# A change to a kernel

A Trainium2 kernel in Tile for eight cores. Each change is traced through the code before it is run; then its result is given, and at the end why.

## The inputs

From the reference program:

~~~python
kernel_name = 'mk_decoder_preln_d1_seqx_r8_5b6403'
~~~

The reference program's inputs, by name, type and shape, before any split over the cores:

~~~text
x: bfloat16 [32, 128, 128]
ctx_1024: bfloat16 [32, 77, 128]
L0_attn_Wq: bfloat16 [128, 128]
L0_attn_bq: bfloat16 [128]
L0_attn_Wk: bfloat16 [128, 128]
L0_attn_bk: bfloat16 [128]
L0_attn_Wv: bfloat16 [128, 128]
L0_attn_bv: bfloat16 [128]
L0_attn_Wp: bfloat16 [128, 128]
L0_attn_bp: bfloat16 [128]
L0_xattn_Wq: bfloat16 [128, 128]
L0_xattn_bq: bfloat16 [128]
L0_xattn_Wk: bfloat16 [128, 128]
L0_xattn_bk: bfloat16 [128]
L0_xattn_Wv: bfloat16 [128, 128]
L0_xattn_bv: bfloat16 [128]
L0_xattn_Wo: bfloat16 [128, 128]
L0_xattn_bo: bfloat16 [128]
L0_ffn_Wg: bfloat16 [128, 8]
L0_ffn_bg: bfloat16 [8]
L0_ffn_W1: bfloat16 [8, 128, 512]
L0_ffn_b1: bfloat16 [8, 512]
L0_ffn_W2: bfloat16 [8, 512, 128]
L0_ffn_b2: bfloat16 [8, 128]
L0_ffn_gamma: bfloat16 [128]
L0_ffn_beta: bfloat16 [128]
~~~

## The kernel

This version passes the check below.

~~~python
import numpy as np
import ml_dtypes
from contextlib import ExitStack
from concourse import bass, mybir
from concourse.libnrt import (
    PhysicalAddress,
    get_dma_mask_from_physical,
    logical_to_physical_core_id,
)
BF = mybir.dt.bfloat16
F32 = mybir.dt.float32
ACT = mybir.ActivationFunctionType
OP = mybir.AluOpType
AX = mybir.AxisListType
ET = mybir.EngineType
SHARD = ("core_a", "core_b", "hbm")
PSUM = bass.MemoryType.PSUM
NK = 77
VW = 56
SC = float(1.0 / np.sqrt(8.0))
def input_shard_spec():
    return {"x": (SHARD, None, None), "ctx_1024": (SHARD, None, None)}
def _consts():
    d = np.arange(128)
    inv = 1.0 / 10000.0 ** (np.arange(0, 8, 2, dtype=np.float32) / 8)
    fr = np.arange(128, dtype=np.float32)[None, :] * inv[(d % 8) // 2][:, None]
    cos = np.cos(fr)
    sin = np.sin(fr) * np.where(d % 2 == 0, -1.0, 1.0)[:, None]
    f32 = np.concatenate([cos, sin], axis=1).astype(np.float32)
    mask = np.zeros((128, 4, 128), np.float32)
    for j in range(4):
        mask[(d % 32) // 8 == j, j, :] = 1.0
    bf = np.concatenate([np.eye(128, dtype=np.float32), mask.reshape(128, 512)], axis=1)
    return f32, bf.astype(ml_dtypes.bfloat16)
def kernel(tc, ins, outs):
    nc = tc.nc
    out = outs[0]
    f32c, bfc = _consts()
    d_f32 = nc.inline_tensor(f32c, name="c_f32")
    d_bf = nc.inline_tensor(bfc, name="c_bf")
    P = lambda s: "L0_" + s
    with ExitStack() as ctx:
        cpool = ctx.enter_context(tc.tile_pool(name="const", bufs=1))
        wk = ctx.enter_context(tc.tile_pool(name="work", bufs=2))
        hp = ctx.enter_context(tc.tile_pool(name="hid", bufs=3))
        ps_s = ctx.enter_context(tc.tile_pool(name="ps_s", bufs=2, space=PSUM))
        ps_m = ctx.enter_context(tc.tile_pool(name="ps_m", bufs=3, space=PSUM))
        ps_w = ctx.enter_context(tc.tile_pool(name="ps_w", bufs=1, space=PSUM))
        ctx.enter_context(tc.manual_schedule())
        def ct(name, shape, dt=BF):
            return cpool.tile(shape, dt, name=name)
        def mps(shape, dt=F32):
            return ps_m.tile(shape, dt, name="mp", tag="mp")
        sp = nc.sync
        xb = ct("xb", [128, 4, 128])
        cb = ct("cb", [128, 640])
        cf = ct("cf", [128, 256], F32)
        ident = cb[:, 0:128]
        mask4 = cb[:, 128:640].rearrange("p (j t) -> p j t", j=4)
        cosT, sinT = cf[:, 0:128], cf[:, 128:256]
        ones = ct("ones", [128, 256])
        nc.vector.memset(ones[:], 1.0)
        nhalf = ct("nhalf", [128, 2], F32)
        nc.vector.memset(nhalf[:], -0.5)
        eps = ct("eps", [128, 1], F32)
        nc.vector.memset(eps[:], 1e-5)
        rows = ct("rows", [128, 10, 128])
        BQ, BK, BQS, BKS, BV, BP, CQ, CK, CV, CO = range(10)
        nc.gpsimd.memset(rows[:], 0.0)
        xv = ins["x"][:, :, :].rearrange("b t d -> t b d")
        sp.dma_start(out=xb[:, 0:2, :], in_=xv[:, 0:2, :])
        sp.dma_start(out=xb[:, 2:4, :], in_=xv[:, 2:4, :])
        sp.dma_start(out=cb[:], in_=d_bf[:, :])
        def loadw(name, key, eng=sp):
            t = ct(name, [128, 128])
            eng.dma_start(out=t[:], in_=ins[P(key)][:, :])
            return t
        def loadrow(i, key, eng=sp):
            eng.dma_start(out=rows[0:1, i, :], in_=ins[P(key)][None, :])
        wq = loadw("wq", "attn_Wq")
        wkk = loadw("wk", "attn_Wk")
        loadrow(BQ, "attn_bq")
        loadrow(BK, "attn_bk")
        sp.dma_start(out=cf[:], in_=d_f32[:, :])
        wv = loadw("wv", "attn_Wv")
        loadrow(BV, "attn_bv")
        cx = ct("cx", [NK, 4, 128])
        sp.dma_start(out=cx[:], in_=ins["ctx_1024"][:, :, :].rearrange("b k d -> k b d"))
        w2r = ct("w2r", [128, 4, 128])
        WK2, WV2, WQ2, WO2 = range(4)
        def loadx(i, key):
            sp.dma_start(out=w2r[:, i, :], in_=ins[P("xattn_" + key)][:, :])
        loadx(WK2, "Wk")
        loadx(WV2, "Wv")
        loadx(WQ2, "Wq")
        loadx(WO2, "Wo")
        loadrow(CK, "xattn_bk")
        loadrow(CV, "xattn_bv")
        wp = loadw("wp", "attn_Wp")
        loadrow(BP, "attn_bp")
        loadrow(CQ, "xattn_bq")
        loadrow(CO, "xattn_bo")
        xp = ct("xp", [128, 2, 2, 128])
        for p in range(2):
            sp.dma_start(
                out=xp[:, p],
                in_=ins["x"][2 * p : 2 * p + 2, :, :].flatten().rearrange("(t i d) -> t i d", i=2, d=128),
            )
        w1 = ct("w1", [128, 8, 512])
        wl = ct("wl", [128, 8, 512])
        wg = ct("wg", [128, 8])
        wgl = ct("wgl", [128, 8])
        w2 = ct("w2", [128, 8, 4, 128])
        b2 = ct("b2", [128, 2, 128])
        gam = ct("gam", [128, 128])
        bet = ct("bet", [128, 128])
        nc.gpsimd.memset(b2[:], 0.0)
        W1 = ins[P("ffn_W1")]
        sp.dma_start(out=wg[0:127, :], in_=ins[P("ffn_Wg")][0:127, :])
        sp.dma_start(out=wg[127:128, :], in_=ins[P("ffn_bg")][None, :])
        sp.dma_start(out=wgl[:], in_=ins[P("ffn_Wg")][127:128, :].to_broadcast([128, 8]))
        sp.dma_start(out=w1[0:127, :, :], in_=W1[:, 0:127, :].rearrange("e d h -> d e h"))
        sp.dma_start(out=w1[127:128, :, :], in_=ins[P("ffn_b1")][:, :].unsqueeze(0))
        sp.dma_start(
            out=wl[:], in_=W1[:, 127:128, :].rearrange("e o h -> o e h").to_broadcast([128, 8, 512])
        )
        sp.dma_start(
            out=w2[:], in_=ins[P("ffn_W2")][:, :, :].rearrange("e (c p) d -> p e c d", p=128)
        )
        for b in range(2):
            sp.dma_start(out=b2[8 * b : 8 * b + 8, b, :], in_=ins[P("ffn_b2")][:, :])
        sp.dma_start(out=gam[:], in_=ins[P("ffn_gamma")][None, :].to_broadcast([128, 128]))
        sp.dma_start(out=bet[:], in_=ins[P("ffn_beta")][None, :].to_broadcast([128, 128]))
        onesp = ct("onesp", [128, VW])
        nc.gpsimd.memset(onesp[:], 0.0)
        nc.gpsimd.memset(onesp[:, 24:32], 1.0)
        va = ct("va", [128, 4, 16, VW])
        vx = ct("vx", [NK, 4, 16, VW])
        for p in range(2):
            nc.vector.memset(va[:, 2 * p : 2 * p + 2], 0.0)
        xhb = [ct(f"xhb{p}", [128, 2, 128]) for p in range(2)]
        cbb = [ct(f"cbb{p}", [128, 128]) for p in range(2)]
        every = [ct(f"every{p}", [128, 8, 2, 128]) for p in range(2)]
        wsw = ct("wsw", [128, 2, 128])
        def swap(copy, dst, src):
            o = dst.rearrange("p (c s) -> p c s", s=2)
            v = src.rearrange("p (c s) -> p c s", s=2)
            copy(out=o[:, :, 0], in_=v[:, :, 1])
            copy(out=o[:, :, 1], in_=v[:, :, 0])
        def ln_moments(srcs, mv=None):
            n = len(srcs)
            st = wk.tile([128, n, 6], F32, name="st", tag=f"st{n}")
            if mv is None:
                mv = wk.tile([128, n, 2], F32, name="mv", tag=f"mv{n}", bufs=4)
            for i, src in enumerate(srcs):
                nc.vector.bn_stats(out=st[:, i, :], in_=src)
            for i in range(n):
                nc.vector.bn_aggr(out=mv[:, i, :], in_=st[:, i, :])
            return mv
        def ln_stats(srcs, into=None):
            n = len(srcs)
            mv = ln_moments(srcs, into and into[0])
            ve = wk.tile([128, n], F32, name="ve", tag=f"ve{n}")
            nc.vector.tensor_scalar(
                out=ve[:].unsqueeze(2), in0=mv[:, :, 1:2], scalar1=1e-5, scalar2=None, op0=OP.add
            )
            rs = into[1] if into else wk.tile([128, n], F32, name="rs", tag=f"rs{n}", bufs=4)
            nc.gpsimd.tensor_tensor(out=rs[:], in0=ve[:], in1=nhalf[:, 0:n], op=OP.pow)
            return mv, rs
        def ln_apply(dst, src, mv, rs, i=0):
            nc.vector.tensor_scalar(
                out=dst,
                in0=src,
                scalar1=mv[:, i, 0:1],
                scalar2=rs[:, i : i + 1],
                op0=OP.subtract,
                op1=OP.mult,
            )
        flat = lambda t: t.rearrange("p b t -> p (b t)")
        pself = [[ct(f"ps{b}{h}", [128, 8, 128]) for h in range(2)] for b in range(4)]
        pcross = [[ct(f"pc{b}{h}", [NK, 8, 128]) for h in range(2)] for b in range(4)]
        xhT = [ct(f"xhT{p}", [128, 2, 128]) for p in range(2)]
        comb = [ct(f"comb{p}", [128, 2, 8], F32) for p in range(2)]
        acc = [ct(f"acc{p}", [128, 2, 128], F32) for p in range(2)]
        xbt = [ct(f"xbt{p}", [128, 2, 128], F32) for p in range(2)]
        xh = [ct(f"xh{p}", [128, 2, 128], F32) for p in range(2)]
        q2m = [ct(f"q2m{b}", [128, 4, 128]) for b in range(4)]
        xn = [ct(f"xn{p}", [128, 2, 128]) for p in range(2)]
        xt = [ct(f"xt{p}", [128, 2, 128]) for p in range(2)]
        n2 = [ct(f"n2{b}", [128, 128]) for b in range(4)]
        t2 = [ct(f"t2{b}", [128, 128]) for b in range(4)]
        qk = ct("qk", [128, 2, 512])
        qm = ct("qm", [128, 4, 4, 128])
        def ln1(p):
            src = [xb[:, 2 * p + b, :] for b in range(2)]
            mv = ln_moments(src)
            lv = wk.tile([128, 2], F32, name="lv", tag="lv")
            nc.scalar.activation(out=lv[:].unsqueeze(2), in_=mv[:, :, 1:2], func=ACT.Ln, bias=eps[:])
            rs = wk.tile([128, 2], F32, name="rs", tag="rs2", bufs=4)
            nc.scalar.activation(out=rs[:], in_=lv[:], func=ACT.Exp, scale=-0.5)
            sts1[p] = src, mv, rs
        def ln1_apply(p):
            src, mv, rs = sts1[p]
            for b in range(2):
                ln_apply(xn[p][:, b, :], src[b], mv, rs, b)
        def tr1(p):
            pt = mps([128, 2, 128], BF)
            for b in range(2):
                nc.tensor.transpose(pt[:, b, :], xn[p][:, b, :], ident)
            nc.scalar.copy(out=xt[p][:], in_=pt[:])
        def proj(p):
            if p == 0:
                pq = ps_s.tile([128, 4, 256], F32, name="pq", tag="s")
                qs = [pq[:, i, :] for i in range(4)]
                halves = [pq[:, 0:2, :], pq[:, 2:4, :]]
            else:
                halves = [mps([128, 2, 256]) for _ in range(2)]
                qs = [h[:, i, :] for h in halves for i in range(2)]
            for i, (w, r) in enumerate(
                ((wq[:], BQ), (wkk[:], BK), (wsw[:, 0, :], BQS), (wsw[:, 1, :], BKS))
            ):
                nc.tensor.matmul(qs[i], rows[:, r, :], ones[:], start=True, stop=False)
                nc.tensor.matmul(qs[i], w, flat(xt[p][:]), start=False, stop=True)
            return halves
        def rope(p, pq, bs):
            n = len(bs)
            sl = slice(128 * bs[0], 128 * bs[-1] + 128)
            ta = wk.tile([128, 2, n, 128], BF, name="ta", tag=f"ta{n}")
            tb = wk.tile([128, 2, n, 128], BF, name="tb", tag=f"tb{n}")
            for t, i, cs in ((ta, 0, cosT), (tb, 1, sinT)):
                nc.vector.tensor_tensor(
                    out=t[:],
                    in0=pq[i][:, :, sl].rearrange("p i (b t) -> p i b t", b=n),
                    in1=cs.unsqueeze(1).unsqueeze(1).to_broadcast([128, 2, n, 128]),
                    op=OP.mult,
                )
            nc.vector.tensor_tensor(
                out=qk[:, :, 256 * p + sl.start : 256 * p + sl.stop], in0=ta[:].rearrange("p i b t -> p i (b t)"),
                in1=tb[:].rearrange("p i b t -> p i (b t)"), op=OP.add,
            )
            for b in bs:
                nc.vector.tensor_tensor(
                    out=qm[:, 2 * p + b],
                    in0=qk[:, 0:1, 256 * p + 128 * b : 256 * p + 128 * b + 128].to_broadcast([128, 4, 128]),
                    in1=mask4,
                    op=OP.mult,
                )
        def vself(p):
            pv = mps([128, 2, 128])
            for b in range(2):
                nc.tensor.matmul(pv[:, b, :], ones[:, 0:128], rows[:, BV, :], start=True, stop=False)
                nc.tensor.matmul(pv[:, b, :], xt[p][:, b, :], wv[:], start=False, stop=True)
            for b in range(2):
                nc.scalar.copy(out=va[:, 2 * p + b, :, 24:32], in_=pv[:, b, :].rearrange("p (h d) -> p h d", d=8))
        stile = {}
        def smm(i, hf):
            b = i % 4
            if i < 4:
                n, keys, q = 128, qk[:, 1, 128 * b : 128 * b + 128], qm[:, b]
            else:
                n, keys, q = NK, kx[:, b, :], q2m[b][:]
            s = ps_s.tile([128, 2, 512], F32, name="s", tag="s")
            for gg in range(2):
                g = 2 * hf + gg
                nc.tensor.matmul(
                    s[0:n, gg, :],
                    keys[32 * g : 32 * g + 32, :],
                    q[32 * g : 32 * g + 32, :, :].rearrange("p j t -> p (j t)"),
                    start=True,
                    stop=True,
                )
            stile[i, hf] = (s, n)
        def sexp(i, hf):
            s, n = stile.pop((i, hf))
            nc.scalar.activation(
                out=(pself if i < 4 else pcross)[i % 4][hf][:].rearrange("p h t -> p (h t)"),
                in_=s[0:n].rearrange("p a t -> p (a t)"),
                func=ACT.Exp,
                scale=SC,
            )
        def values(po, n, probs, vals):
            for j in range(4):
                for g in range(4):
                    h = 4 * g + j
                    lo = 24 - 8 * j
                    nc.tensor.matmul(
                        po[32 * g : 32 * g + 32, :],
                        onesp[0:n, lo : lo + 32] if vals is None else vals[:, h, lo : lo + 32],
                        probs[h // 8][:, h % 8, :],
                        start=j == 0,
                        stop=j == 3,
                    )
        ots = ct("ots", [128, 4, 128])
        otc = ct("otc", [128, 4, 128])
        sts = [None] * 8
        sts1 = {}
        po = {}
        def dens(i):
            po[i] = mps([128, 2, 128])
            values(po[i][:, 1], 128 if i < 4 else NK, (pself if i < 4 else pcross)[i % 4], None)
        def vals(i):
            b = i % 4
            if i < 4:
                values(po[i][:, 0], 128, pself[b], va[:, b])
            else:
                values(po[i][:, 0], NK, pcross[b], vx[:, b])
        span = ct("span", [128, 2, 8], F32)
        def norm_ln(i):
            lds[i] = wk.tile([128, 128], F32, name="ld", tag="ld")
            nc.scalar.activation(out=lds[i][:], in_=po[i][:, 1], func=ACT.Ln)
        def norm_exp(i):
            rcs[i] = wk.tile([128, 128], F32, name="rc", tag="rc")
            nc.scalar.activation(out=rcs[i][:], in_=lds.pop(i)[:], func=ACT.Exp, scale=-1.0)
        def norm_mul(i):
            ot = ots if i < 4 else otc
            nc.vector.tensor_tensor(out=ot[:, i % 4, :], in0=po[i][:, 0], in1=rcs.pop(i)[:], op=OP.mult)
        def spans(i):
            o = po.pop(i) if i < 7 else po[i]
            for k, op in ((0, OP.max), (1, OP.min)):
                nc.vector.tensor_reduce(out=span[:, k, i : i + 1], in_=o[:, 1], axis=AX.X, op=op)
        def x1(i):
            x = xps[i] = mps([128, 128])
            nc.tensor.matmul(x[:], ident, xb[:, i, :], start=True, stop=False)
            nc.tensor.matmul(x[:], ones[:, 0:128], rows[:, BP, :], start=False, stop=False)
            nc.tensor.matmul(x[:], ots[:, i, :], wp[:], start=False, stop=True)
            sts[i] = ln_stats([x[:]])
        def x2(p, again=False):
            if again:
                x = xps[4 + p]
            elif p == 0:
                x = xps[4] = mps([128, 2, 128])
            else:
                x = xps[5] = ps_w.tile([128, 2, 128], F32, name="x2", tag="wps")
            for i in range(2):
                nc.tensor.matmul(x[:, i, :], ident, xp[:, p, i, :], start=True, stop=False)
                for bias in (BP, CO):
                    nc.tensor.matmul(x[:, i, :], ones[:, 0:128], rows[:, bias, :], start=False, stop=False)
                for o, w in ((ots, wp[:]), (otc, w2t[:, WO2, :])):
                    nc.tensor.matmul(
                        x[:, i, :], flat(o[:, 2 * p : 2 * p + 2])[:, i::2], w, start=False, stop=o is otc
                    )
            sts[4 + p] = ln_stats([x[:, i, :] for i in range(2)], sts[4 + p] if again else None)
        def tr2(i):
            pts[i] = mps([128, 128], BF)
            nc.tensor.transpose(pts[i][:], n2[i][:], ident)
        def ap3(p):
            for i in range(2):
                ln_apply(xhb[p][:, i, 0:127], xps[4 + p][:, i, 0:127], *sts[4 + p], i)
        def tr3(p):
            pts[4 + p] = mps([128, 2, 128], BF)
            for i in range(2):
                nc.tensor.transpose(pts[4 + p][:, i, :], xhb[p][:, i, :], ident)
        def evac2(i):
            nc.scalar.copy(out=t2[i][:], in_=pts.pop(i)[:])
        def evac3(p):
            nc.scalar.copy(out=xhT[p][:], in_=pts.pop(4 + p)[:])
        def rest(p):
            x = xps[4 + p]
            for i in range(2):
                ln_apply(xh[p][:, i, :], x[:, i, :], *sts[4 + p], i)
            nc.vector.tensor_tensor(
                out=xbt[p][:], in0=x[:], in1=bet[:].unsqueeze(1).to_broadcast([128, 2, 128]), op=OP.add
            )
        lds = {}
        rcs = {}
        xps = {}
        pts = {}
        pqs = {}
        def q2(i):
            pqs[i] = mps([128, 1, 128])
            nc.tensor.matmul(pqs[i][:, 0, :], rows[:, CQ, :], ones[:, 0:128], start=True, stop=False)
            nc.tensor.matmul(pqs[i][:, 0, :], w2t[:, WQ2, :], t2[i][:], start=False, stop=True)
        def mask2(i):
            nc.vector.tensor_tensor(
                out=q2m[i][:], in0=pqs.pop(i)[:].to_broadcast([128, 4, 128]), in1=mask4, op=OP.mult
            )
        gts = {}
        def gate_c(p):
            pl = mps([128, 2, 8])
            for b in range(2):
                nc.tensor.matmul(pl[:, b, :], xhT[p][:, b, :], wg[:], start=True, stop=True)
            lg = wk.tile([128, 2, 8], F32, name="lg", tag="lg")
            nc.vector.tensor_copy(out=lg[:], in_=pl[:])
            mx = wk.tile([128, 2, 8], F32, name="mx", tag="mx")
            for b in range(2):
                nc.vector.max(out=mx[:, b, :], in_=lg[:, b, :])
            sel = wk.tile([128, 2, 8], F32, name="sel", tag="sel")
            lc = wk.tile([128, 2, 8], F32, name="lc", tag="lc")
            sm = wk.tile([128, 2, 1], F32, name="sm", tag="sm")
            nc.vector.tensor_tensor(out=sm[:], in0=mx[:, :, 0:1], in1=mx[:, :, 1:2], op=OP.add)
            nc.vector.tensor_tensor(
                out=sel[:], in0=lg[:], in1=mx[:, :, 1:2].to_broadcast([128, 2, 8]), op=OP.is_ge
            )
            nc.vector.scalar_tensor_tensor(
                out=lc[:], in0=sm[:].to_broadcast([128, 2, 8]), scalar=-0.5, in1=lg[:], op0=OP.mult, op1=OP.add
            )
            gts[p] = lc, sel
        def gate_t(p):
            lc, sel = gts.pop(p)
            th = wk.tile([128, 2, 8], F32, name="th", tag="th")
            nc.scalar.activation(out=th[:], in_=lc[:], func=ACT.Tanh)
            nc.vector.scalar_tensor_tensor(
                out=th[:], in0=th[:], scalar=1.0, in1=sel[:], op0=OP.add, op1=OP.mult
            )
            nc.vector.tensor_scalar(out=comb[p][:], in0=th[:], scalar1=0.5, scalar2=None, op0=OP.mult)
            nc.vector.tensor_copy(
                out=cbb[p][:, 0:16], in_=comb[p][:].rearrange("p b e -> p (b e)")
            )
        def gate_b(p):
            pt = mps([128, 128], BF)
            nc.tensor.transpose(pt[:], cbb[p][:], ident)
            cT = wk.tile([128, 128], BF, name="cT", tag="cT")
            nc.vector.tensor_copy(out=cT[:], in_=pt[:])
            gts[p] = cT
        def gate_d(p):
            cT = gts.pop(p)
            pb = mps([128, 2, 128])
            nc.tensor.matmul(flat(pb[:]), cT[:], flat(b2[:]), start=True, stop=True)
            nc.vector.tensor_tensor(out=acc[p][:], in0=pb[:], in1=xh[p][:], op=OP.add)
        hts = {}
        ups = {}
        pys = {}
        def up_mm(p, e):
            s = ups[p, e] = ps_s.tile([128, 4, 256], F32, name="hs", tag="s")
            for c in range(4):
                nc.tensor.matmul(
                    s[:, c, :], w1[:, e, c * 128 : (c + 1) * 128], flat(xhT[p][:]), start=True, stop=True
                )
        def up_act(p, e):
            s = ups.pop((p, e))
            if (p, e) not in hts:
                hts[p, e] = hp.tile([128, 4, 256], BF, name="hT", tag="hT")
            nc.scalar.activation(
                out=hts[p, e][:].rearrange("p c t -> p (c t)"),
                in_=s[:].rearrange("p c t -> p (c t)"),
                func=ACT.Gelu,
            )
        def up(p, e):
            up_mm(p, e)
            up_act(p, e)
        def down(p, e):
            hT = hts.pop((p, e))
            py = mps([128, 2, 128])
            for b in range(2):
                for c in range(4):
                    nc.tensor.matmul(
                        py[:, b, :],
                        hT[:, c, 128 * b : 128 * b + 128],
                        w2[:, e, c, :],
                        start=c == 0,
                        stop=c == 3,
                    )
            pys[p, e] = py
        def addto(p, e):
            py = pys.pop((p, e))
            for b in range(2):
                nc.vector.scalar_tensor_tensor(
                    out=acc[p][:, b, :],
                    in0=py[:, b, :],
                    scalar=comb[p][:, b, e : e + 1],
                    in1=acc[p][:, b, :],
                    op0=OP.mult,
                    op1=OP.add,
                )
        mine = [ct(f"mine{p}", [128, 2, 128]) for p in range(2)]
        def finish(p):
            mv, rs = ln_stats([acc[p][:, b, :] for b in range(2)])
            z = wk.tile([128, 2, 128], F32, name="z", tag="z")
            for b in range(2):
                nc.vector.scalar_tensor_tensor(
                    out=z[:, b, :], in0=acc[p][:, b, :], scalar=mv[:, b, 0:1], in1=gam[:],
                    op0=OP.subtract, op1=OP.mult,
                )
            for b in range(2):
                nc.vector.scalar_tensor_tensor(
                    out=mine[p][:, b, :], in0=z[:, b, :], scalar=rs[:, b : b + 1], in1=xbt[p][:, b, :],
                    op0=OP.mult, op1=OP.add,
                )
        def send(p, cc):
            ev = every[p][:]
            for arm in tc.SwitchCoreId([ET.Pool]):
                rank = arm.logical % 8
                node = arm.node_id_4
                base = arm.logical - rank
                phys = [logical_to_physical_core_id(base + r, node, trn_type="TRN2") for r in range(8)]
                if rank == 0:
                    n = sum(bin(get_dma_mask_from_physical(phys[r], phys[0])).count("1") for r in range(1, 8))
                    if p == 0:
                        cc.wait_entry_barrier(synchronizes=[every[0][:], every[1][:]])
                    nc.gpsimd.tensor_copy(out=ev[:, 0], in_=mine[p][:])
                    cc.wait_inc(cc.sems[p], n, acquire=[ev])
                else:
                    pa = PhysicalAddress.from_phys(phys[0], node_id=node)
                    cc.remote_dma(
                        ev[:, rank],
                        mine[p][:],
                        remote_sem=cc.sems[p],
                        pid=pa.pnc,
                        routing_id=pa.rid,
                        dma_engine_mask=get_dma_mask_from_physical(phys[rank], phys[0]),
                    )
        def store(p):
            ov = out[:, :, :].flatten().rearrange("(r q t k) -> q t r k", r=8, q=2, t=128)
            nc.sync.dma_start(out=ov[p], in_=every[p][:].rearrange("t r i d -> t r (i d)"))
        def w1sub(e):
            nc.gpsimd.tensor_tensor(out=w1[0:127, e], in0=w1[0:127, e], in1=wl[0:127, e], op=OP.subtract)
        wps = ps_w.tile([128, 512], F32, name="wps", tag="wps")
        def warm(n, rhs=None):
            rhs = cb[:, 0:512] if rhs is None else rhs
            for _ in range(n):
                nc.tensor.matmul(wps[:, 0 : rhs.shape[-1]], ones[:, 0:128], rhs, start=True, stop=True)
        LIM = 1e17
        within = ct("within", [128, 2, 8])
        flag = ct("flag", [1, 1], mybir.dt.int32)
        def guard_cmp():
            for k, lim, op in ((0, LIM, OP.is_le), (1, 1.0 / LIM, OP.is_ge)):
                nc.gpsimd.tensor_scalar(
                    out=within[:, k], in0=span[:, k], scalar1=lim, scalar2=None, op0=op
                )
        def guard_flag():
            pf = mps([1, 16])
            nc.tensor.matmul(
                pf[:], ones[:, 0:1], within[:].rearrange("p a b -> p (a b)"), start=True, stop=True
            )
            least = wk.tile([1, 1], F32, name="least", tag="least")
            nc.vector.tensor_reduce(out=least[:], in_=pf[:], axis=AX.X, op=OP.min)
            nc.vector.tensor_scalar(out=flag[:], in0=least[:], scalar1=127.5, scalar2=None, op0=OP.is_lt)
        gq = ct("gq", [128, 128])
        gkm = ct("gkm", [128, 4, 128])
        gv = ct("gv", [128, 16, VW])
        gx = ct("gx", [128, 128])
        gd = ct("gd", [128, 2, 4, 128], F32)
        gp = ct("gp", [128, 2, 4, 128])
        def safe_attention(n, q, k, v, probs, o):
            nc.vector.tensor_copy(out=gv[0:n], in_=v)
            nc.vector.tensor_tensor(
                out=gkm[:, :, 0:n], in0=k.to_broadcast([128, 4, n]), in1=mask4[:, :, 0:n], op=OP.mult
            )
            for hf in range(2):
                s = ps_s.tile([128, 2, 512], F32, name="gs", tag="s")
                for gg in range(2):
                    g = 2 * hf + gg
                    nc.tensor.matmul(
                        s[:, gg, 0 : 4 * n],
                        q[32 * g : 32 * g + 32, :],
                        gkm[32 * g : 32 * g + 32, :, 0:n],
                        start=True,
                        stop=True,
                    )
                sv = s[:, :, 0 : 4 * n].rearrange("p a (j t) -> p a j t", j=4)
                mx = wk.tile([128, 2, 4, 1], F32, name="gm", tag="gm")
                nc.vector.tensor_reduce(out=mx[:, :, :, 0], in_=sv, axis=AX.X, op=OP.max)
                nc.vector.tensor_tensor(
                    out=gd[:, :, :, 0:n], in0=sv, in1=mx[:].to_broadcast([128, 2, 4, n]), op=OP.subtract
                )
                nc.scalar.activation(out=gd[:, :, :, 0:n], in_=gd[:, :, :, 0:n], func=ACT.Exp, scale=SC)
                den = wk.tile([128, 2, 4, 1], F32, name="gn", tag="gn")
                nc.vector.tensor_reduce(out=den[:, :, :, 0], in_=gd[:, :, :, 0:n], axis=AX.X, op=OP.add)
                nc.vector.reciprocal(out=den[:], in_=den[:])
                nc.vector.tensor_tensor(
                    out=gp[:, :, :, 0:n], in0=gd[:, :, :, 0:n], in1=den[:].to_broadcast([128, 2, 4, n]), op=OP.mult
                )
                pt = mps([128, 8, 128], BF)
                for h in range(8):
                    nc.tensor.transpose(pt[0:n, h, :], gp[:, h // 4, h % 4, 0:n], ident)
                nc.scalar.copy(out=probs[hf][:], in_=pt[0:n])
            po = mps([128, 1, 128])
            values(po[:, 0], n, probs, gv[0:n])
            nc.vector.tensor_copy(out=o, in_=po[:])
        def safe_batch(b):
            at = bass.ds(b * 128, 128)
            one = bass.ds(b, 1)
            nc.vector.tensor_copy(out=gq[:], in_=qk[:, 0, at])
            nc.vector.tensor_copy(out=gx[:], in_=xb[:, one, :])
            safe_attention(128, gq[:], qk[:, 1:2, at], va[:, one], pself[0], ots[:, one, :])
            nc.vector.tensor_copy(out=gq[:], in_=ots[:, one, :])
            x = mps([128, 128])
            nc.tensor.matmul(x[:], ident, gx[:], start=True, stop=False)
            nc.tensor.matmul(x[:], ones[:, 0:128], rows[:, BP, :], start=False, stop=False)
            nc.tensor.matmul(x[:], gq[:], wp[:], start=False, stop=True)
            ln_apply(n2[0][:], x[:], *ln_stats([x[:]]))
            tr2(0)
            evac2(0)
            q2(0)
            nc.vector.tensor_copy(out=gq[:], in_=pqs.pop(0)[:, 0, :])
            safe_attention(NK, gq[:], kx[:, one, :], vx[:, one], pcross[0], otc[:, one, :])
        nc.scalar.preload_act_table_set("natural_log_exp_and_others")
        warm(18, ones[:])
        ln1(0)
        ln1(1)
        ln1_apply(0)
        swap(nc.scalar.copy, wsw[:, 0, :], wq[:])
        swap(nc.scalar.copy, wsw[:, 1, :], wkk[:])
        swap(nc.gpsimd.tensor_copy, rows[:, BQS, :], rows[:, BQ, :])
        swap(nc.gpsimd.tensor_copy, rows[:, BKS, :], rows[:, BK, :])
        tr1(0)
        ln1_apply(1)
        warm(1)
        pq0 = proj(0)
        nc.gpsimd.memset(vx[:], 0.0)
        for p in range(2):
            nc.gpsimd.memset(xhb[p][:, :, 127:128], 1.0)
            nc.gpsimd.memset(cbb[p][:], 0.0)
        rope(0, pq0, [0])
        tr1(1)
        vself(0)
        pq1 = proj(1)
        rope(0, pq0, [1])
        smm(0, 0)
        sexp(0, 0)
        rope(1, pq1, [0, 1])
        warm(2)
        smm(0, 1)
        sexp(0, 1)
        vself(1)
        smm(1, 0)
        warm(2)
        w2t = ct("w2t", [128, 4, 128])
        cxt = ct("cxt", [128, 4, NK])
        def ctx_t():
            ptw = mps([128, 4, 128], BF)
            for i in range(4):
                nc.tensor.transpose(ptw[:, i, :], w2r[:, i, :], ident)
            nc.scalar.copy(out=w2t[:], in_=ptw[:])
            ptc = mps([128, 4, 80], BF)
            for b in range(4):
                nc.tensor.transpose(ptc[:, b, 0:NK], cx[:, b, :], ident[0:NK, 0:NK])
            nc.vector.tensor_copy(out=cxt[:], in_=ptc[:, :, 0:NK])
        kx = ct("kx", [128, 4, NK])
        def ctx_k():
            pk = mps([128, 4, NK])
            nc.tensor.matmul(
                pk[:], rows[:, CK, :], ones[:, 0:NK].unsqueeze(1).to_broadcast([128, 4, NK]), start=True, stop=False
            )
            nc.tensor.matmul(pk[:], w2t[:, WK2, :], cxt[:], start=False, stop=True)
            nc.vector.tensor_copy(out=kx[:], in_=pk[:])
        def ctx_v():
            pv = mps([NK, 4, 128])
            for b in range(4):
                nc.tensor.matmul(pv[:, b, :], ones[:, 0:NK], rows[:, CV, :], start=True, stop=False)
                nc.tensor.matmul(pv[:, b, :], cxt[:, b, :], w2t[:, WV2, :], start=False, stop=True)
            nc.scalar.copy(out=vx[:, :, :, 24:32], in_=pv[:].rearrange("p b (h d) -> p b h d", d=8))
        for i in range(1, 9):
            dens(i - 1)
            if 3 <= i <= 6:
                q2(i - 3)
                mask2(i - 3)
            vals(i - 1)
            if 2 <= i <= 5:
                ln_apply(n2[i - 2][:], xps[i - 2][:], *sts[i - 2])
            if i < 8:
                smm(i, 1)
                sexp(i, 0)
            norm_ln(i - 1)
            norm_exp(i - 1)
            if i == 8:
                spans(7)
                break
            norm_mul(i - 1)
            spans(i - 1)
            sexp(i, 1)
            if i < 7:
                warm(2 if i > 4 else 1)
                smm(i + 1, 0)
            if i <= 4:
                x1(i - 1)
            if 2 <= i <= 5:
                tr2(i - 2)
                evac2(i - 2)
            if i == 6:
                x2(0)
            if i == 7:
                ap3(0)
                warm(3)
                tr3(0)
                evac3(0)
                rest(0)
            if i == 1:
                ctx_t()
            if i == 2:
                ctx_k()
                ctx_v()
            if i < 7:
                warm(2 if i > 2 else 1)
            if i == 2:
                nc.gpsimd.tensor_tensor(out=wg[0:127], in0=wg[0:127], in1=wgl[0:127], op=OP.subtract)
            if 2 <= i < 7:
                w1sub(i - 2)
        nc.scalar.preload_act_table_set("gelu_and_others")
        guard_cmp()
        gate_c(0)
        norm_mul(7)
        up_mm(0, 0)
        guard_flag()
        gate_t(0)
        up_mm(0, 1)
        up_act(0, 0)
        up_act(0, 1)
        unsafe = nc.values_load(flag[0:1, 0:1], min_val=0, max_val=1)
        with tc.If(unsafe != 0):
            with tc.For_i(0, 4, 1) as b:
                safe_batch(b)
            x2(0)
            ap3(0)
            tr3(0)
            evac3(0)
            rest(0)
            gate_c(0)
            gate_t(0)
            for e in range(2):
                up_mm(0, e)
                up_act(0, e)
        gate_b(0)
        x2(1)
        gate_d(0)
        for e in range(5, 8):
            w1sub(e)
        up(0, 2)
        down(0, 0)
        up(0, 3)
        addto(0, 0)
        down(0, 1)
        addto(0, 1)
        ap3(1)
        rest(1)
        up(0, 4)
        for p in range(2):
            nc.gpsimd.memset(every[p][:], 0.0)
        down(0, 2)
        addto(0, 2)
        seq = [(0, e) for e in range(8)] + [(1, e) for e in range(8)]
        with tc.collective(
            replica_groups=[list(range(8))], shared_outs=[every[0][:], every[1][:]], sems=2
        ) as cc:
            for i in range(3, 16):
                if i + 2 < 16:
                    up(*seq[i + 2])
                down(*seq[i])
                addto(*seq[i])
                if i == 3:
                    tr3(1)
                    evac3(1)
                if i == 4:
                    gate_c(1)
                if i == 5:
                    gate_t(1)
                if i == 6:
                    gate_b(1)
                if i == 7:
                    gate_d(1)
                if i == 7:
                    finish(0)
                if i == 8:
                    send(0, cc)
                    store(0)
            finish(1)
            send(1, cc)
        store(1)
~~~

## The check

Each version is built for the chip and then run in the instruction-level simulator with its race detector on. The run must end, and the outputs must be finite and agree with the reference within bounds. A version can fail by a data race, a semaphore race, a deadlock, NaN or inf, wrong values, a read of memory that it has not written, or a refusal by the build. The simulator fills memory that was never written with NaN and refuses most reads of bytes that still belong to an earlier tile. Tile gives a tile its slot at its first write; tiles of one tag take their slots in the order in which the code first writes them, while other ready work may be reordered; a deadlock over slots is found when the kernel is built.

## Change 1, to the kernel above

~~~diff
--- before.py
+++ after.py
@@ -176,6 +176,12 @@
                 op0=OP.subtract,
                 op1=OP.mult,
             )
+        wps = ps_w.tile([128, 512], F32, name="wps", tag="wps")
+        def warm(n, rhs=None):
+            rhs = cb[:, 0:512] if rhs is None else rhs
+            w = rhs.shape[-1]
+            for _ in range(n):
+                nc.tensor.matmul(wps[:, 512 - w : 512], ones[:, 0:128], rhs, start=True, stop=True)
         flat = lambda t: t.rearrange("p b t -> p (b t)")
         pself = [[ct(f"ps{b}{h}", [128, 8, 128]) for h in range(2)] for b in range(4)]
         pcross = [[ct(f"pc{b}{h}", [NK, 8, 128]) for h in range(2)] for b in range(4)]
@@ -325,12 +331,7 @@
             nc.tensor.matmul(x[:], ots[:, i, :], wp[:], start=False, stop=True)
             sts[i] = ln_stats([x[:]])
         def x2(p, again=False):
-            if again:
-                x = xps[4 + p]
-            elif p == 0:
-                x = xps[4] = mps([128, 2, 128])
-            else:
-                x = xps[5] = ps_w.tile([128, 2, 128], F32, name="x2", tag="wps")
+            x = xps[4 + p] = wps[:, 256 * p : 256 * p + 256].rearrange("t (i d) -> t i d", i=2)
             for i in range(2):
                 nc.tensor.matmul(x[:, i, :], ident, xp[:, p, i, :], start=True, stop=False)
                 for bias in (BP, CO):
@@ -359,7 +360,7 @@
             for i in range(2):
                 ln_apply(xh[p][:, i, :], x[:, i, :], *sts[4 + p], i)
             nc.vector.tensor_tensor(
-                out=xbt[p][:], in0=x[:], in1=bet[:].unsqueeze(1).to_broadcast([128, 2, 128]), op=OP.add
+                out=xbt[p][:], in0=x, in1=bet[:].unsqueeze(1).to_broadcast([128, 2, 128]), op=OP.add
             )
         lds = {}
         rcs = {}
@@ -375,7 +376,7 @@
                 out=q2m[i][:], in0=pqs.pop(i)[:].to_broadcast([128, 4, 128]), in1=mask4, op=OP.mult
             )
         gts = {}
-        def gate_c(p):
+        def gate_c(p, again=False):
             pl = mps([128, 2, 8])
             for b in range(2):
                 nc.tensor.matmul(pl[:, b, :], xhT[p][:, b, :], wg[:], start=True, stop=True)
@@ -384,8 +385,11 @@
             mx = wk.tile([128, 2, 8], F32, name="mx", tag="mx")
             for b in range(2):
                 nc.vector.max(out=mx[:, b, :], in_=lg[:, b, :])
-            sel = wk.tile([128, 2, 8], F32, name="sel", tag="sel")
-            lc = wk.tile([128, 2, 8], F32, name="lc", tag="lc")
+            if again:
+                lc, sel = gts[p]
+            else:
+                lc = wk.tile([128, 2, 8], F32, name="lc", tag="lc")
+                sel = wk.tile([128, 2, 8], F32, name="sel", tag="sel")
             sm = wk.tile([128, 2, 1], F32, name="sm", tag="sm")
             nc.vector.tensor_tensor(out=sm[:], in0=mx[:, :, 0:1], in1=mx[:, :, 1:2], op=OP.add)
             nc.vector.tensor_tensor(
@@ -421,15 +425,16 @@
         ups = {}
         pys = {}
         def up_mm(p, e):
-            s = ups[p, e] = ps_s.tile([128, 4, 256], F32, name="hs", tag="s")
+            if (p, e) not in ups:
+                ups[p, e] = ps_s.tile([128, 4, 256], F32, name="hs", tag="s")
+            s = ups[p, e]
             for c in range(4):
                 nc.tensor.matmul(
                     s[:, c, :], w1[:, e, c * 128 : (c + 1) * 128], flat(xhT[p][:]), start=True, stop=True
                 )
         def up_act(p, e):
             s = ups.pop((p, e))
-            if (p, e) not in hts:
-                hts[p, e] = hp.tile([128, 4, 256], BF, name="hT", tag="hT")
+            hts[p, e] = hp.tile([128, 4, 256], BF, name="hT", tag="hT")
             nc.scalar.activation(
                 out=hts[p, e][:].rearrange("p c t -> p (c t)"),
                 in_=s[:].rearrange("p c t -> p (c t)"),
@@ -504,17 +509,12 @@
             nc.sync.dma_start(out=ov[p], in_=every[p][:].rearrange("t r i d -> t r (i d)"))
         def w1sub(e):
             nc.gpsimd.tensor_tensor(out=w1[0:127, e], in0=w1[0:127, e], in1=wl[0:127, e], op=OP.subtract)
-        wps = ps_w.tile([128, 512], F32, name="wps", tag="wps")
-        def warm(n, rhs=None):
-            rhs = cb[:, 0:512] if rhs is None else rhs
-            for _ in range(n):
-                nc.tensor.matmul(wps[:, 0 : rhs.shape[-1]], ones[:, 0:128], rhs, start=True, stop=True)
         LIM = 1e17
         within = ct("within", [128, 2, 8])
         flag = ct("flag", [1, 1], mybir.dt.int32)
         def guard_cmp():
             for k, lim, op in ((0, LIM, OP.is_le), (1, 1.0 / LIM, OP.is_ge)):
-                nc.gpsimd.tensor_scalar(
+                nc.vector.tensor_scalar(
                     out=within[:, k], in0=span[:, k], scalar1=lim, scalar2=None, op0=op
                 )
         def guard_flag():
@@ -537,7 +537,7 @@
                 out=gkm[:, :, 0:n], in0=k.to_broadcast([128, 4, n]), in1=mask4[:, :, 0:n], op=OP.mult
             )
             for hf in range(2):
-                s = ps_s.tile([128, 2, 512], F32, name="gs", tag="s")
+                s = ups[0, hf][:].rearrange("p (a c) t -> p a (c t)", a=2)
                 for gg in range(2):
                     g = 2 * hf + gg
                     nc.tensor.matmul(
@@ -645,7 +645,8 @@
             if 3 <= i <= 6:
                 q2(i - 3)
                 mask2(i - 3)
-            vals(i - 1)
+            if i != 7:
+                vals(i - 1)
             if 2 <= i <= 5:
                 ln_apply(n2[i - 2][:], xps[i - 2][:], *sts[i - 2])
             if i < 8:
@@ -654,8 +655,10 @@
             norm_ln(i - 1)
             norm_exp(i - 1)
             if i == 8:
-                spans(7)
                 break
+            if i == 7:
+                x2(0)
+                vals(6)
             norm_mul(i - 1)
             spans(i - 1)
             sexp(i, 1)
@@ -667,14 +670,9 @@
             if 2 <= i <= 5:
                 tr2(i - 2)
                 evac2(i - 2)
-            if i == 6:
-                x2(0)
             if i == 7:
                 ap3(0)
-                warm(3)
-                tr3(0)
-                evac3(0)
-                rest(0)
+                warm(2, cb[:, 0:256])
             if i == 1:
                 ctx_t()
             if i == 2:
@@ -684,36 +682,38 @@
                 warm(2 if i > 2 else 1)
             if i == 2:
                 nc.gpsimd.tensor_tensor(out=wg[0:127], in0=wg[0:127], in1=wgl[0:127], op=OP.subtract)
-            if 2 <= i < 7:
+            if 2 <= i < 8:
                 w1sub(i - 2)
+        spans(7)
+        warm(1, cb[:, 0:256])
+        tr3(0)
+        evac3(0)
         nc.scalar.preload_act_table_set("gelu_and_others")
         guard_cmp()
+        norm_mul(7)
+        guard_flag()
         gate_c(0)
-        norm_mul(7)
         up_mm(0, 0)
-        guard_flag()
-        gate_t(0)
         up_mm(0, 1)
-        up_act(0, 0)
-        up_act(0, 1)
         unsafe = nc.values_load(flag[0:1, 0:1], min_val=0, max_val=1)
         with tc.If(unsafe != 0):
             with tc.For_i(0, 4, 1) as b:
                 safe_batch(b)
-            x2(0)
+            x2(0, True)
             ap3(0)
             tr3(0)
             evac3(0)
-            rest(0)
-            gate_c(0)
-            gate_t(0)
-            for e in range(2):
-                up_mm(0, e)
-                up_act(0, e)
+            gate_c(0, True)
+            up_mm(0, 0)
+            up_mm(0, 1)
+        x2(1)
+        gate_t(0)
+        up_act(0, 0)
+        up_act(0, 1)
         gate_b(0)
-        x2(1)
+        rest(0)
         gate_d(0)
-        for e in range(5, 8):
+        for e in range(6, 8):
             w1sub(e)
         up(0, 2)
         down(0, 0)
~~~

### Trace

1. The hunks, in order.
- `wps` and `warm` move above `flat`. `warm` now writes `wps[:, 512 - w : 512]`. Tag `wps`, pool `ps_w`, one bank.
- `x2` takes `wps[:, 256 * p : 256 * p + 256]` for both p, instead of an `mp` tile and a second `wps` tile.
- `rest` passes `in0=x`, because x is now a view.
- `gate_c` gains `again`, which reuses `lc` and `sel`.
- `up_mm` reuses `ups[p, e]`. `up_act` always creates an `hT` tile.
- `guard_cmp` moves from GpSimd to VectorE.
- `safe_attention` takes its scores from `ups[0, hf]`.
- In the loop, `vals(6)` and `x2(0)` move inside trip 7, and the `warm`, `tr3`, `evac3`, `rest` and `spans(7)` placements change. `w1sub` runs to i = 7.
- The tail is reordered: `gate_t`, `up_act` and `rest(0)` come after the If, and `x2(1)` comes before them.

2. Can a warm-up matmul overwrite x2(0)? `wps` holds 512 fp32, exactly one 2 KiB bank. The first call, `warm(18, ones[:])`, has w = 256 and writes columns 256 to 511. Default calls have w = 512 and write all columns; the last comes in trip 6 under `if i < 7`. x2(0) is written in trip 7 to columns 0 to 255. After it come `warm(2, cb[:, 0:256])` and `warm(1, cb[:, 0:256])`, both on 256 to 511. Next, x2(1) writes 256 to 511, and no `warm` follows. So columns 0 to 255 survive until `rest(0)`, and columns 256 to 511 until `rest(1)`.

3. Those later matmuls carry `start=True` in the same bank. Does that harm x2(0)'s data? The Trainium skill's PSUM page says that the first matmul of a group clears written-bits over the bank and the quadrants it writes, not data. The danger is a group still open when the bits are cleared. x2(0) runs i = 0 through five matmuls to `stop=o is otc`, then i = 1, all on TensorE in program order. No warm-up falls between them, and x2(1) begins after both are closed. No partial sum is lost.

4. Is there a bank conflict between VectorE reads of the low half and TensorE writes of the high half? `ap3(0)` reads columns 0 to 255 while `warm(2, ...)` follows, and `rest(0)` reads them after x2(1). The PSUM page makes such an overlap a collision even for disjoint columns. All these accesses are to one tile, and Tile serializes same-bank accesses of two engines within a tensor. Waits are generated, so the pair is ordered.

5. Are x2(0)'s operands ready in its new place? It reads `otc[:, 0:2]`, written by `norm_mul(4)` in trip 5 and `norm_mul(5)` in trip 6, and `ots[:, 0:2]` from earlier. Both precede trip 7. `vals(6)` then follows `norm_ln(6)` and precedes `norm_mul(6)`, which reads `po[6][:, 0]`. The group of `dens(6)` on `po[6][:, 1]` is closed by then, so the bit clear of `vals` is harmless.

6. Slots of `mp` (three): trip 6 gives po[5] and, before its `vals`, pqs[3]; trip 7 gives po[6]; trip 8 gives po[7]; then come pts[4] from `tr3(0)`, `pf` and `pl`. pts[4] needs the slot of pqs[3] or po[5], both fully read by trip 6. `pf` needs a slot whose last reader is at the latest `spans(6)`. `pl` may need po[7]'s slot or an older one; po[7]'s last reader is `norm_mul(7)`, written before `guard_flag()` and `gate_c(0)`. No allocation waits for a later instruction. x2 holding no `mp` slot frees one.

7. Slots of `s` (two): smm(7,0) and smm(7,1) are drained by `sexp(7, 0)` and `sexp(7, 1)` in trip 7. `up_mm(0, 0)` and `up_mm(0, 1)` then take both slots and keep them across the If. Could the If need a third? `safe_attention` uses `ups[0, hf]`, with hf 0 and 1 both present since `up_act` has not popped them. The inner `up_mm` calls find the keys too. The next new one is `up(0, 2)`, after both `up_act` calls. There is no cycle.

8. Shape of the borrowed view: `[128, 4, 256]` under `"p (a c) t -> p a (c t)"` with a = 2 gives `[128, 2, 512]`, one bank per a. For n = 128 the matmul fills 512 columns; for n = 77 it fills 308, and `sv` reads exactly those. After the loop, `up_mm(0, 0)` and `up_mm(0, 1)` rewrite both tiles whole before `up_act`. The loop's back edge is a full barrier, so reuse between trips is ordered.

9. State shared by both paths. `gate_c(0, True)` reads `gts[0]`, still there because `gate_t` pops it only after the If, and writes `lc` and `sel` in place. `x2(0, True)` writes statistics into the existing `sts[4]`. Does `sts[4]` survive until `rest(0)`? Tags `mv2` and `rs2` have four buffers: ln1 twice, x2(0) third, x2(1) fourth; the fifth is `finish(0)`, later. They survive.

10. Removed work inside the If: `rest(0)`, `gate_t(0)` and `up_act` now run once after it, on rewritten inputs. `rest(0)` precedes `gate_d(0)`, which reads `xh[0]`, and `finish(0)`, which reads `xbt[0]`. `gate_t(0)` precedes `gate_b(0)` and the first `addto`.

11. Activation tables: the If now leaves Exp's set as the last one needed, while Tanh and Gelu follow the join. On the untaken path the gelu set was preloaded. On the taken path a load is needed after the join; the table pages say loads are placed per block, before the functions that need them. How the builder treats a join is not printed.

12. `w1sub`: trips 2 to 7 give e = 0 to 5, the tail gives 6 and 7, so each runs once and before its `up`. `guard_cmp` on VectorE reads fp32 SBUF and writes bf16 SBUF, which is legal. `spans(7)` precedes it, so `span` column 7 is written. `rest`'s `in0=x` has shape [128, 2, 128], and slices of a view serve `bn_stats` and `ln_apply`. `tr3(0)` reads `xhb[0]` with column 127 memset earlier.

13. Weighing. No fault is met on the printed lines; the table load after the join stays slightly open, and only on the taken path. The riskiest new access is `rest(0)` reading `wps[:, 0:256]` after `x2(1)`; it is closed by `512 - w` with w = 256 after trip 6 and by the same-tile bank ordering. The version is expected to pass.

Verdict before the run: it passes the check (chance of passing: 87 in 100).

### Result

The version passed the check.

## Why change 1 passed

A near version deadlocked:

~~~text
concourse.bass_interp.DeadlockException: Deadlock detected!
Tile gs_978 (needed by I-962, BassTileLoopBlock from kernel.py::700) is waiting for a slot of tag 's' of pool 'ps_s' (bufs=2); all of that tag's slots are held by hs_937, hs_942.
If the tiles on a line above must be live at the same time, raise bufs= for their tag or give some of them another tag.
Core 0 deadlocked waiting for tile slot gs_978 (space=PSUM, bytes=524288, tag=Some("s_ps_s_104")) in instruction I-962
Core 0, ins I-1121, InstMatmult from kernel.py::336 deadlocked waiting for instruction I-962, BassTileLoopBlock from kernel.py::700 to start in instruction I-1121
[cut]
~~~

From that version to this one:

~~~diff
--- before.py
+++ after.py
@@ -538,5 +538,5 @@
             )
             for hf in range(2):
-                s = ps_s.tile([128, 2, 512], F32, name="gs", tag="s")
+                s = ups[0, hf][:].rearrange("p (a c) t -> p a (c t)", a=2)
                 for gg in range(2):
                     g = 2 * hf + gg
~~~

The weakest point is the pair of `s` slots held across the If. `ps_s` has `bufs=2`. The tail writes `up_mm(0, 0)` and `up_mm(0, 1)` before `unsafe`, while their readers, `up_act(0, 0)` and `up_act(0, 1)`, now stand after the If. Both slots therefore stay held through `safe_batch`.

The near version's inner tile, `s = ps_s.tile([128, 2, 512], F32, name="gs", tag="s")`, needed a third slot. The message, from the tool, says so: `gs_978`, needed by loop block I-962, waits while `hs_937` and `hs_942` hold all the slots. These are the two `up_mm` tiles: only `up_mm` makes tiles with `name="hs"`, and `up_mm(0, 0)` and `up_mm(0, 1)` are its only calls before the If. Their release needs `up_act`, behind the If that contains the waiting loop.

`s = ups[0, hf][:].rearrange("p (a c) t -> p a (c t)", a=2)` takes no slot. It borrows the two held tiles, and its [128, 2, 512] view fits them. The scores destroy their contents, but `up_mm(0, 0)` and `up_mm(0, 1)` inside the If refill the same tiles, since `if (p, e) not in ups` finds the keys.

The original kernel kept its own `gs` tile safely because `up_act(0, 0)` and `up_act(0, 1)` stood before the If and let the slots go.

On a chip. No chip run of this version is shown, and a pass in the simulator leaves that open.

The trace in hindsight. Step 7 decided it: both slots held across the If, the borrowed `ups[0, hf]` and no third tile. That is the near version's fault exactly. Step 8 adds that the borrowed data is rewritten.



Step 11 left open how table loads are placed at the join. On that point the pass shows only that the build accepts the code; no printed line shows that the taken path executed, so its table load and its results are not run as far as the page shows. The slot doubts of steps 6 and 7 are settled by the build, since the deadlock check covers the If's body whichever path runs.

To carry over. When a tile's last reader is moved past an If or loop block, count the slots of its tag that stay held across the block and check that nothing inside asks for one more; if the block borrows a held tile, check that its contents are rewritten before that reader.
